# A change to a kernel

A Trainium2 kernel in raw Bass. Each change is traced through the code before it is run; then its result is given, and at the end why.

## The inputs

From the reference program:

~~~python
kernel_name = 'mk_sandwich_d2_jaxref_r8_e8e8c6'
~~~

The reference program's inputs, by name, type and shape:

~~~text
L0_attn_x: float32 [4, 512, 256]
L0_attn_W_in: float32 [1156, 256]
L0_attn_conv_w: float32 [640, 4]
L0_attn_conv_b: float32 [640]
L0_attn_A_log: float32 [4]
L0_attn_dt_bias: float32 [4]
L0_attn_D: float32 [4]
L0_attn_W_out: float32 [256, 512]
L0_ffn_W1: float32 [1024, 256]
L0_ffn_W2: float32 [256, 1024]
L0_ffn_W3: float32 [1024, 256]
L1_attn_memory: float32 [256, 128]
L1_attn_Wq: float32 [1024, 256]
L1_attn_Wk: float32 [1024, 128]
L1_attn_Wv: float32 [1024, 128]
L1_attn_Wo: float32 [256, 1024]
L1_attn_log_beta: float32 [8]
L1_attn_g_state: float32 [256]
L1_attn_b_state: float32 [256]
L1_attn_g_mem: float32 [128]
L1_attn_b_mem: float32 [128]
L1_ffn_ln1_w: float32 [256]
L1_ffn_ln2_w: float32 [256]
L1_ffn_kv_d_w: float32 [256, 64]
L1_ffn_q_d_w: float32 [256, 64]
L1_ffn_k_u_w: float32 [64, 128]
L1_ffn_v_u_w: float32 [64, 256]
L1_ffn_q_u_w: float32 [64, 128]
L1_ffn_rope_k_w: float32 [256, 128]
L1_ffn_rope_q_w: float32 [64, 128]
L1_ffn_o_w: float32 [256, 256]
L1_ffn_sh_gate: float32 [256, 128]
L1_ffn_sh_up: float32 [256, 128]
L1_ffn_sh_down: float32 [128, 256]
L1_ffn_r_gate: float32 [7, 256, 128]
L1_ffn_r_up: float32 [7, 256, 128]
L1_ffn_r_down: float32 [7, 128, 256]
L1_ffn_router_w: float32 [256, 7]
L1_ffn_router_b: float32 [7]
~~~

## The kernel

This version passes the check below. Parts that the changes do not touch are left out, as marked.

~~~python
from contextlib import ExitStack
import itertools
import numpy as np
import concourse.bass as bass
from concourse import mybir
F32 = mybir.dt.float32
BF16 = mybir.dt.bfloat16
ALU = mybir.AluOpType
ACT = mybir.ActivationFunctionType
AX = mybir.AxisListType
P = 128
B, S, D = 4, 512, 256
TPB = S // P
TILES = B * TPB
KD = D // P
DI, DS, NH0 = 512, 64, 4
DCONV = 4
CJ = NH0 + 2
WIN = 2 * DI + 2 * DS + NH0
HID = 1024
HT = HID // P
NHM, NMEM, MD = 8, 256, 128
KN = NMEM // P
STEPS = 3
NHA, HDA, LAT = 16, 16, 64
NG = 4
# ... lines 27 to 30 left out
VEC = {}
# ... lines 32 to 37 left out
NVEC = _at
def at(i, per, n):
    return i * per + n
def norm_stats(dve, src, stats, mv):
    dve.bn_stats(stats, src)
    dve.drain()
    return dve.bn_aggr(mv, stats)
def load_block(nc, T):
    with nc.Block() as block:
        @block.gpsimd
        def _(pool):
            pool.memset(T["half_neg"][:], -0.5)
            pool.memset(T["eps"][:], EPS)
            pool.memset(T["eps_ssm"][:], EPS_SSM)
# ... lines 52 to 59 left out
def layer0_block(nc, T, dram):
    X, ident, tri, vec, w_in, w_out = (T[n] for n in ("X", "ident", "tri", "vec", "w_in", "w_out"))
    w1, w3, had, fly = (T[n] for n in ("w1", "w3", "had", "fly"))
    w2h = T["w2"]
    col = lambda name: vec[:, VEC[name][0]:VEC[name][1]]
    sems = []
    with ExitStack() as ctx:
        def sb(name, shape, dt=F32):
            return ctx.enter_context(nc.sbuf_tensor(name, shape, dt))
        def sem(name):
            sems.append(nc.alloc_semaphore(name=name))
# ... lines 71 to 85 stand in the diff
        expn = sb("m_expn", [P, TPB * NH0])
        den = sb("m_den", [P, TPB * NH0])
        zz = sb("m_zz", [P, TPB * NH0])
        zsq = sb("m_zsq", [P, TPB * NH0])
# ... lines 90 to 97 stand in the diff
        cs_k = sb("m_cs_k", [P, NH0])
        seg = sb("m_seg", [P, NH0, P])
        left = sb("m_left", [P, NH0])
# ... lines 101 to 111 stand in the diff
        ysq = sb("m_ysq", [P, DI])
        ms = sb("m_ms", [P, 1])
        ms_eps = sb("m_ms_eps", [P, 1])
        rms = sb("m_rms", [P, 1])
        yz = sb("m_yz", [P, DI])
        yzT = sb("m_yzT", [P, DI // P, P])
        ostats = sb("m_ostats", [P, 6])
        omv = sb("m_omv", [P, 2])
# ... lines 120 to 139 stand in the diff
            "proj_done", "conv_in_ready", "conv_ready", "silu_ready"))
        dt_done, z_done, z_ready = sem("m_dt_done"), sem("m_z_done"), sem("m_z_ready")
        a_ready, nabs_ready, expn_ready, dA_ready = (sem("m_" + n) for n in (
            "a_ready", "nabs_ready", "expn_ready", "dA_ready"))
        xt_in_psum, xt_ready, bc_in_psum, cb_ready, cs_done, seg_ready, exp_ready = (sem("m_" + n) for n in (
            "xt_in_psum", "xt_ready", "bc_in_psum", "cb_ready", "cs_done", "seg_ready", "exp_ready"))
        xd_ready, xds_ready, W_ready, y_done, st_done, state_ready, yv_ready = (sem("m_" + n) for n in (
            "xd_ready", "xds_ready", "W_ready", "y_done", "st_done", "state_ready", "yv_ready"))
        ms_ready, rms_ready, yz_ready, yzT_in_psum, yzT_ready, o_done, omv_ready, ors_ready, x_ready = (
            sem("m_" + n) for n in ("ms_ready", "rms_ready", "yz_ready", "yzT_in_psum", "yzT_ready", "o_done",
                                    "omv_ready", "ors_ready", "x_ready"))
        fly_ready, had_done, w2h_ready = sem("f_fly_ready"), sem("f_had_done"), sem("f_w2h_ready")
        f_mv_ready, f_rstd_ready, f_xn_ready = sem("f_mv_ready"), sem("f_rstd_ready"), sem("f_xn_ready")
        f_xnT_in_psum, f_xnT_ready = sem("f_xnT_in_psum"), sem("f_xnT_ready")
        gate_done, up_done, gate_ready, hidden_ready = (sem("f_" + n) for n in (
            "gate_done", "up_done", "gate_ready", "hidden_ready"))
        f_o_done, f_omv_ready, f_ors_ready, f_x_ready = (sem("f_" + n) for n in (
            "o_done", "omv_ready", "ors_ready", "x_ready"))
        block = ctx.enter_context(nc.Block())
        def tap(j, k):
            n = P if j < NH0 else DS
            return vec[0:n, VEC["conv_w"][0] + j * DCONV + k:VEC["conv_w"][0] + j * DCONV + k + 1]
        def heads(ap):
            return ap.unsqueeze(2).to_broadcast([ap.shape[0], NH0, P])
        def z_bank(t):
# ... lines 165 to 176 stand in the diff
            for name in LOAD_SMALL:
                sp.dma_start(T[name][:], dram[name]).then_inc(T["s_small"], 16)
            for name in LOAD_SSM:
                sp.dma_start(T[name][:], dram[name]).then_inc(T["s_ssm"], 16)
            sp.dma_start(X[:, TPB:, :], dram["x"][:, TPB:, :]).then_inc(T["s_xs"], 16)
            for name in LOAD_FFN:
                sp.dma_start(T[name][:], dram[name]).then_inc(T["s_ffn"], 16)
            for name in LOAD_MEM:
                sp.dma_start(T[name], dram[name]).then_inc(T["s_mem"], 16)
        @block.vector
        def _(dve):
# ... lines 188 to 204 left out
            def f_row_stats(f):
                dve.wait_ge(x_ready, at(f, TPB, TPB))
                for t in range(TPB):
                    dve.bn_stats(f_stats[:, t, :], X[:, f * TPB + t, :])
                dve.drain()
                for t in range(TPB):
                    last = dve.bn_aggr(f_mv[:, t, :], f_stats[:, t, :])
                last.then_inc(f_mv_ready, 1)
            def f_normed_rows(f):
                dve.wait_ge(f_rstd_ready, f + 1)
                dve.wait_ge(xnT_in_psum, min(f + 2, B))
                for t in range(TPB):
                    last = dve.tensor_scalar(xn[:, t, :], X[:, f * TPB + t, :], f_mv[:, t, 0:1], f_rstd[:, t:t + 1],
                                             ALU.subtract, ALU.mult)
                last.then_inc(f_xn_ready, 1)
# ... lines 220 to 227 left out
            def steps(b):
# ... lines 229 to 251 left out
                dve.tensor_copy(dA_rep[:], dA[:].unsqueeze(2).to_broadcast([P, TPB * NH0, P])).then_inc(dA_ready, 1)
            def convolve(b, *js):
                for j in js:
                    n = P if j < NH0 else DS
                    dve.wait_ge(conv_in_ready, at(b, CJ, j + 1))
# ... lines 257 to 262 left out
            def hide(f, *js):
                for j in js:
                    if f < 0:
                        continue
                    if f == 0 and j == 0:
# ... lines 268 to 285 stand in the diff
            def chunk_sums(b, t):
# ... lines 287 to 329 left out
            def cycle(b):
# ... lines 331 to 374 left out
                f_out(f, 2)
                chunk_out(b, 2)
                f_stats_out(f, 3)
# ... lines 378 to 384 stand in the diff
            dve.wait_ge(a_ready, 1)
# ... lines 386 to 396 stand in the diff
            four = lambda ap: ap.rearrange("p (h q) -> p h q", h=NH0)
            def row_rstd(b):
                pool.wait_ge(mv_ready, b + 1)
                pool.tensor_tensor(var_eps[:], mv[:, :, 1], T["eps"][:, 0:TPB], ALU.add)
                pool.drain()
                pool.tensor_tensor(rstd[:], var_eps[:], T["half_neg"][:, 0:TPB], ALU.pow).then_inc(rstd_ready, 1)
            def f_row_rstd(f):
                pool.wait_ge(f_mv_ready, f + 1)
                pool.tensor_tensor(f_var_eps[:], f_mv[:, :, 1], T["eps"][:, 0:TPB], ALU.add)
                pool.drain()
                pool.tensor_tensor(f_rstd[:], f_var_eps[:], T["half_neg"][:, 0:TPB], ALU.pow).then_inc(f_rstd_ready, 1)
# ... lines 408 to 426 left out
                pool.tensor_tensor(rms[:], ms_eps[:], T["half_neg"][:, 0:1], ALU.pow).then_inc(rms_ready, 1)
            def out_rstd(b, t):
                pool.wait_ge(omv_ready, at(b, TPB, t + 1))
                pool.tensor_tensor(ove[:], omv[:, 1:2], T["eps"][:, 0:1], ALU.add)
                pool.drain()
                pool.tensor_tensor(ors[:], ove[:], T["half_neg"][:, 0:1], ALU.pow).then_inc(ors_ready, 1)
            def f_out_rstd(f, t):
                if f < 0:
                    return
                pool.wait_ge(f_omv_ready, at(f, TPB, t + 1))
                pool.tensor_tensor(f_ove[:, t:t + 1], f_omv[:, t, 1:2], T["eps"][:, 0:1], ALU.add)
                pool.drain()
                pool.tensor_tensor(f_ors[:, t:t + 1], f_ove[:, t:t + 1], T["half_neg"][:, 0:1],
                                   ALU.pow).then_inc(f_ors_ready, 1)
            def cycle(b):
                f, more = b - 1, b + 1 < B
# ... lines 443 to 454 left out
                f_out_rstd(f, 1)
                out_rstd(b, 1)
                gate_rms(b, 3)
                f_out_rstd(f, 2)
# ... lines 459 to 465 stand in the diff
            pool.wait_ge(xn_ready, 1)
            src, to, span = T["w2"], T["fly"], 1
            while span < HT:
                a = src[:].rearrange("p (g two h) d -> p g two (h d)", two=2, h=span)
                o = to[:].rearrange("p (g two h) d -> p g two (h d)", two=2, h=span)
                pool.tensor_tensor(o[:, :, 0, :], a[:, :, 0, :], a[:, :, 1, :], ALU.add)
                last = pool.tensor_tensor(o[:, :, 1, :], a[:, :, 0, :], a[:, :, 1, :], ALU.subtract)
                if 2 * span < HT:
                    pool.drain()
                src, to, span = to, src, 2 * span
# ... lines 476 to 483 stand in the diff
            act.activation(neg_a[:], col("A_log"), ACT.Exp).then_inc(a_ready, 1)
            def columns(b):
                act.wait_ge(xnT_in_psum, b + 1)
                for k in range(KD):
                    last = act.activation(xnT[:, k, :], bank[CS + k][:], ACT.Copy)
                last.then_inc(xnT_ready, 1)
            def f_columns(f):
                act.wait_ge(f_xnT_in_psum, f + 1)
                for k in range(KD):
                    last = act.activation(f_xnT[:, k, :], bank[F_GATE + k][:], ACT.Copy)
                last.then_inc(f_xnT_ready, 1)
            def steps(b):
                act.wait_ge(nabs_ready, b + 1)
                act.activation(expn[:], nabs[:], ACT.Exp).then_inc(expn_ready, 1)
            def conv_columns(b, *js):
                for j in js:
# ... lines 500 to 502 left out
                    act.activation(conv[0:n, j, :], bank[conv_bank(j)][0:n, :], ACT.Identity, scale=tap(j, DCONV - 1),
                                   bias=vec[0:n, VEC["conv_b"][0] + j:VEC["conv_b"][0] + j + 1]).then_inc(conv_in_ready, 1)
            def conv_silu(b, *js):
                for j in js:
                    n = P if j < NH0 else DS
                    act.wait_ge(conv_ready, at(b, CJ, j + 1))
                    act.activation(conv[0:n, j, :], conv[0:n, j, :], ACT.Silu).then_inc(silu_ready, 1)
            def z_silu(b, *ts):
                for t in ts:
                    act.wait_ge(z_done, at(b, TPB, t + 1))
                    act.activation(zs[:, t, :], bank[z_bank(t)][:], ACT.Silu).then_inc(z_ready, 1)
            def open_gate(f, *js):
                for j in js:
                    if f < 0:
                        continue
# ... lines 518 to 524 stand in the diff
                    act.wait_ge(xds_ready, at(b, TPB, t - 1))
                act.activation(xt[:, t % 2, :], bank[TURN][:], ACT.Copy).then_inc(xt_ready, 1)
            def chunk_decay(b, t):
# ... lines 528 to 535 left out
                act.activation(ecs[:, t % 2], bank[CS][0:DS, :].rearrange("p (h q) -> p h q", h=NH0),
                               ACT.Exp).then_inc(exp_ready, 1)
# ... lines 538 to 545 left out
            def weights(b, j):
# ... lines 547 to 549 left out
                act.activation(w2h[:, 2 * j:2 * j + 2, :], bank[j % 2][:], ACT.Copy,
                               scale=float(HID) ** -0.5).then_inc(w2h_ready, 1)
            def cycle(b):
                f, more = b - 1, b + 1 < B
# ... lines 554 to 594 left out
                if more:
                    columns(b + 1)
# ... lines 597 to 604 stand in the diff
            def columns(b):
                pe.wait_ge(xn_ready, b + 1)
                for k in range(KD):
                    for t in range(TPB):
                        last = pe.transpose(bank[CS + k][:, t * P:(t + 1) * P], xn[:, t, k * P:(k + 1) * P], ident[:])
                last.then_inc(xnT_in_psum, 1)
            def f_columns(f):
                pe.wait_ge(f_xn_ready, f + 1)
                if f:
                    pe.wait_ge(f_x_ready, at(f, TPB, 0))
                for k in range(KD):
                    for t in range(TPB):
                        last = pe.transpose(bank[F_GATE + k][:, t * P:(t + 1) * P], xn[:, t, k * P:(k + 1) * P], ident[:])
                last.then_inc(f_xnT_in_psum, 1)
# ... lines 619 to 637 left out
            def project_z(b, *ts):
                for t in ts:
                    pe.wait_ge(conv_in_ready, at(b, CJ, t + 3))
# ... lines 641 to 644 left out
            def f_pair(f, *js):
                for j in js:
                    if f < 0:
                        continue
# ... lines 649 to 668 stand in the diff
                if t == 0:
# ... lines 670 to 679 stand in the diff
                if j == 0:
                    pe.wait_ge(fly_ready, 1)
                elif j >= 2:
                    pe.wait_ge(w2h_ready, j - 1)
                pe.matmul(bank[j % 2][:], had[:], fly[:, 2 * j:2 * j + 2, :], start=True, stop=True).then_inc(had_done, 1)
            def chunk_front(b, t):
                cols = slice(t * P, (t + 1) * P)
                if t == 0:
                    pe.wait_ge(dA_ready, b + 1)
                    pe.wait_ge(silu_ready, at(b, CJ, CJ))
# ... lines 690 to 748 left out
            def cycle(b):
                f, more = b - 1, b + 1 < B
# ... lines 751 to 782 left out
                if more:
                    columns(b + 1)
                chunk_out(b, 3)
            columns(0)
# ... lines 787 to 808 stand in the diff
        rstd = sb("w_rstd", [P, KN])
        mn = sb("w_mn", [P, KN, MD])
        mnT = sb("w_mnT", [P, NMEM])
# ... lines 812 to 893 stand in the diff
FIRST_SLOT, LAST_SLOT = -3, TILES * STEPS - 1 + 9
NPAIR = NHM // 2
PASSES = 4
LANES = 4
UNITS = TILES * STEPS
TOP = 8
# ... lines 900 to 904 left out
        self.first, self.last = self.step == 0, self.step == STEPS - 1
def memory_block(nc, T):
    X, ident, vec, G1, G2, G3 = (T[n] for n in ("X", "ident", "vec", "G1", "G2", "G3"))
    col = lambda name, k: vec[:, VEC[name][0] + k:VEC[name][0] + k + 1]
    with ExitStack() as ctx:
        def sb(name, shape, dt=F32):
            return ctx.enter_context(nc.sbuf_tensor(name, shape, dt))
        def sem(name):
            return ctx.enter_context(nc.semaphore("r_" + name))
        bank = ctx.enter_context(nc.psum_tensor("r_bank", [P, 8, 512], F32))
# ... lines 915 to 917 left out
        big = NHM * NMEM
# ... lines 919 to 925 left out
        room = sb("r_room", [P, LANES, NHM, TOP])
# ... lines 927 to 938 left out
        stats = sb("r_stats", [P, LANES, 6])
        mv = sb("r_mv", [P, LANES, 2])
        var2 = sb("r_var2", [P, LANES])
        rstd = sb("r_rstd", [P, LANES])
        xn = sb("r_xn", [P, 2, D])
# ... lines 944 to 952 left out
        stats_ready, rstd_ready, xn_ready, xnT_in_psum, xnT_ready = (sem(n) for n in (
            "stats_ready", "rstd_ready", "xn_ready", "xnT_in_psum", "xnT_ready"))
# ... lines 955 to 964 left out
        out_done, ostats_ready, ors_ready, x_ready = (sem(n) for n in ("out_done", "ostats_ready", "ors_ready", "x_ready"))
# ... lines 966 to 1096 left out
                pool.tensor_tensor(rstd[:, a.lane:a.lane + 1], v, T["half_neg"][:, 0:1], ALU.pow).then_inc(rstd_ready, 1)
# ... lines 1098 to 1170 left out
                pool.tensor_tensor(ove[:], omv[:, 1:2], T["eps"][:, 0:1], ALU.add)
                pool.drain()
                pool.tensor_tensor(ors[:], ove[:], T["half_neg"][:, 0:1], ALU.pow).then_inc(ors_ready, 1)
# ... lines 1174 to 1296 left out
            def transpose(a, *pairs):
                if not a.live:
                    return
                for p in pairs:
                    if a.m * NPAIR + p >= 2:
                        pe.wait_ge(wT_ready, of_unit(a, NPAIR, p - 1))
                    for _ in range(WARM[p]):
                        pe.matmul(bank[:, TB + p % 2, 0:NMEM], ident[:], G1[:, 0, 0, :], start=True, stop=True)
                    pe.wait_ge(dve_weights, of_unit(a, len(DVE_HEADS), sum(h <= 2 * p + 1 for h in DVE_HEADS)))
                    if any(h // 2 == p for h in ACT_HEADS):
                        pe.wait_ge(act_weights, of_unit(a, len(ACT_HEADS), sum(h <= 2 * p + 1 for h in ACT_HEADS)))
                    for i in range(4):
                        h, piece = 2 * p + i // KN, i % KN
                        last = pe.transpose(bank[:, TB + p % 2, i * P:(i + 1) * P], u[a.lane][:, h, piece * P:(piece + 1) * P],
                                            ident[:])
                    last.then_inc(wT_in_psum, 1)
# ... lines 1313 to 1335 left out
def experts_block(nc, T, out):
    X, ident, vec = T["X"], T["ident"], T["vec"]
    kvq_d, k_pe, q_pe, q_rot, rk_pe, rk_rot = (T[n] for n in ("kvq_d", "k_pe", "q_pe", "q_rot", "rk_pe", "rk_rot"))
    cos_t, sin_t, v_u, o_w = (T[n] for n in ("cos_t", "sin_t", "v_u", "o_w"))
    router, before = T["router"], T["before"]
    gate, up, down = T["gate"], T["up"], T["down"]
    col = lambda name, k: vec[:, VEC[name][0] + k:VEC[name][0] + k + 1]
    HA = HDA + 1
    SLOT = 32
# ... lines 1345 to 1351 left out
    P_COLS = 10 * P
    PARTS = [("k", 0), ("q", 0), ("q", 1), ("k", 1), ("q", 2), ("q", 3)]
# ... lines 1354 to 1377 left out
    with ExitStack() as ctx:
        def sb(name, shape, dt=F32):
            return ctx.enter_context(nc.sbuf_tensor(name, shape, dt))
        def sem(name):
            return ctx.enter_context(nc.semaphore(name))
        banks = ctx.enter_context(nc.psum_tensor("e_banks", [P, 8, 512], F32))
        bank = [banks[:, i, :] for i in range(8)]
        LOOK, TURN, GATE, UP = 0, 4, 6, 7
        stats = sb("e_stats", [P, TPB, 6])
        ostats = sb("e_ostats", [P, TPB, 6])
        mv = sb("e_mv", [P, TPB, 2])
        rstd = sb("e_rstd", [P, TPB])
# ... lines 1390 to 1394 left out
        h_rows = [sb(f"e_h_rows{i}", [P, TPB, D]) for i in range(2)]
        xr = sb("e_xr", [P, TPB, D])
        xT = sb("e_xT", [P, KD, S])
        hT = sb("e_hT", [P, KD, S])
# ... lines 1399 to 1410 stand in the diff
            PT.append(turned[:, c0:c0 + 4 * (TPB - kb) * P].rearrange("p (j q) -> p j q", j=4))
        OT = sb("e_OT", [P, S])
        den = sb("e_den", [P, TPB, 4, 1])
        AO = sb("e_AO", [P, TPB, D])
        AOT = sb("e_AOT", [P, KD, S])
        act_gate = sb("e_act_gate", [P, 2, S])
        squares = act_gate[:].rearrange("p a (t d) -> p (a t) d", d=D)
        hidden = AOT
# ... lines 1419 to 1440 left out
        def gate_bank(b, e):
            return GATE if b + 1 < B or e % 2 == 0 else 0
        def up_bank(b, e):
            return UP if b + 1 < B or e % 2 == 0 else 1
# ... lines 1445 to 1539 left out
            def hide(b, e):
                dve.wait_ge(R["up_done"], at(b, NEXP, e + 1))
                dve.wait_ge(R["gated"], at(b, NEXP, e + 1))
                dve.tensor_tensor(hidden[:, e % 2, :], bank[up_bank(b, e)], act_gate[:, e % 2, :],
                                  ALU.mult).then_inc(R["hidden"], 1)
# ... lines 1545 to 1782 left out
            def open_gate(b, e):
                act.wait_ge(R["gate_done"], at(b, NEXP, e + 1))
                if e >= 2:
                    act.wait_ge(R["hidden"], at(b, NEXP, e - 1))
                act.activation(act_gate[:, e % 2, :], bank[gate_bank(b, e)], ACT.Tanh, scale=0.5).then_inc(R["act_gate"], 1)
# ... lines 1788 to 2086 left out
LOAD_SSM = ("w_in", "w_out")
LOAD_FFN = ("w1", "w3", "w2", "had")
LOAD_MEM = ("memory", "wq", "wk", "wv", "wo")
# ... lines 2090 to 2092 left out
def program(nc, dram, shapes, out, upto=4):
    T = {}
    def place(ctx, names):
        for name in names:
            T[name] = ctx.enter_context(nc.sbuf_tensor(name, list(shapes[name]), F32))
    with ExitStack() as keep:
        for name in ("s_x", "s_xs", "s_small", "s_ssm", "s_ffn", "s_mem", "s_moe", "s_exp", "s_out"):
            T[name] = keep.enter_context(nc.semaphore(name))
        T["X"] = keep.enter_context(nc.sbuf_tensor("X", [P, TILES, D], F32))
        for name in ("half_neg", "eps", "eps_ssm"):
            T[name] = keep.enter_context(nc.sbuf_tensor(name, [P, 2 * NHM], F32))
        place(keep, LOAD_SMALL)
        widths = [int(np.prod(shapes[name][1:])) for name in LOAD_MEM]
        T["mem_arena"] = keep.enter_context(nc.sbuf_tensor("mem_arena", [P, sum(widths)], F32))
# ... lines 2107 to 2128 stand in the diff
            @block.sync
            def _(sp):
                if upto < 4:
                    for b in range(B):
                        sp.dma_start(out.rearrange("b (t p) d -> p b t d", p=P)[:, b],
                                     T["X"][:, b * TPB:(b + 1) * TPB, :]).then_inc(T["s_out"], 16)
                sp.wait_ge(T["s_out"], 16 * B)
                sp.wait_ge(T["s_mem"], 16 * len(LOAD_MEM))
# ... lines 2137 to 2140 left out
def shape_constants():
    f = np.float32
    ident = np.eye(P, dtype=f)
# ... lines 2144 to 2159 left out
    before = np.zeros((P, NR, NEXP), f)
# ... lines 2161 to 2166 left out
def lay_out(i):
# ... lines 2168 to 2171 left out
    vec = np.zeros((P, NVEC), np.float32)
# ... lines 2173 to 2200 left out
    def pack(w, first, swap=False, paired=False):
# ... lines 2202 to 2249 left out
~~~

## The check

Each version is built for the chip and then run in the instruction-level simulator with its race detector on. The run must end, and the outputs must be finite and agree with the reference within bounds. A version can fail by a data race, a semaphore race, a deadlock, NaN or inf, wrong values, a read of memory that it has not written, or a refusal by the build. The simulator fills memory that was never written with NaN and refuses most reads of bytes that still belong to an earlier tile. The race detector takes semaphore waits and drains, with what follows from them, as order. Queue order serves between TensorE's matmuls and transposes, except in the row-tile case below; on another engine it does not order a compute instruction's write after an earlier compute instruction's read, whatever the distance. It also counts as data races, when nothing orders them, two engines on one PSUM bank and 32-partition quadrant, reads included; two matmuls from different row tiles of one tiling mode into one bank and quadrant; and two Pool instructions in which different Q7 cores both read or both write the same 16 partitions, the cores being counted from each operand's start partition. A wait on an engine's compute instruction covers its earlier compute instructions. Most reads of SBUF or PSUM bytes last written under another tensor's name are refused, padding included.

## Change 1, to the kernel above

~~~diff
--- before.py
+++ after.py
@@ -71,15 +71,23 @@
             return sems[-1]
         bank = [ctx.enter_context(nc.psum_tensor(f"m_bank{i}", [P, 512], F32)) for i in range(8)]
         F_GATE, F_UP, CS, BC, TURN, Y, ST, O = range(8)
+        room = T["arena"]
+        conv = room[:, 0:CJ * S].rearrange("p (j s) -> p j s", j=CJ)
+        at0 = CJ * S
+        zs = room[:, at0:at0 + TPB * DI].rearrange("p (t d) -> p t d", t=TPB)
+        at0 += TPB * DI
+        dA_rep = room[:, at0:at0 + TPB * NH0 * P].rearrange("p (r q) -> p r q", q=P)
+        at0 += TPB * NH0 * P
+        xt, xd, xds, skip, W = (room[:, at0 + i * 2 * DI:at0 + (i + 1) * 2 * DI].rearrange("p (t d) -> p t d", t=2)
+                                for i in range(5))
+        W = W.rearrange("p t (h q) -> p t h q", h=NH0)
         stats = sb("m_stats", [P, TPB, 6])
         mv = sb("m_mv", [P, TPB, 2])
         var_eps = sb("m_var_eps", [P, TPB])
         rstd = sb("m_rstd", [P, TPB])
-        xn = sb("m_xn", [P, TPB, D])
+        xn = T["m_xn"]
         xnT = sb("m_xnT", [P, KD, S])
         conv_in = sb("m_conv_in", [P, CJ, S + DCONV - 1])
-        conv = sb("m_conv", [P, CJ, S])
-        zs = sb("m_zs", [P, TPB, DI])
         neg_a = sb("m_neg_a", [P, NH0])
         dt_raw = sb("m_dt_raw", [P, TPB, NH0])
         nabs = sb("m_nabs", [P, TPB * NH0])
@@ -90,8 +98,6 @@
         poly = sb("m_poly", [P, TPB * NH0])
         dt = sb("m_dt", [P, TPB, NH0])
         dA = sb("m_dA", [P, TPB * NH0])
-        dA_rep = sb("m_dA_rep", [P, TPB * NH0, P])
-        xt = sb("m_xt", [P, 2, DI])
         Bt = sb("m_Bt", [P, 2, DS])
         CBm = sb("m_CBm", [P, P])
         diag = sb("m_diag", [P, NH0, P])
@@ -101,11 +107,7 @@
         decay = sb("m_decay", [P, NH0, P])
         el = sb("m_el", [P, NH0])
         ecs = sb("m_ecs", [DS, 2, NH0, P])
-        W = sb("m_W", [P, 2, NH0, P])
-        xd = sb("m_xd", [P, 2, DI])
         dst = sb("m_dst", [P, NH0])
-        xds = sb("m_xds", [P, 2, DI])
-        skip = sb("m_skip", [P, 2, DI])
         Ce = sb("m_Ce", [DS, 2, NH0, P])
         state = sb("m_state", [DS, DI])
         yv = sb("m_yv", [P, DI])
@@ -120,20 +122,20 @@
         ove = sb("m_ove", [P, 1])
         ors = sb("m_ors", [P, 1])
         onorm = sb("m_onorm", [P, D])
-        f_stats = sb("f_stats", [P, TPB, 6])
-        f_mv = sb("f_mv", [P, TPB, 2])
-        f_var_eps = sb("f_var_eps", [P, TPB])
-        f_rstd = sb("f_rstd", [P, TPB])
-        f_xnT = sb("f_xnT", [P, KD, S])
-        act_gate = sb("f_act_gate", [P, 2, S])
-        half = sb("f_hidden", [P, HT // 2, S])
+        f_stats = T["f_stats"]
+        f_mv = T["f_mv"]
+        f_var_eps = T["f_var_eps"]
+        f_rstd = T["f_rstd"]
+        f_xnT = T["f_xnT"]
+        act_gate = T["f_act_gate"]
+        half = T["f_hidden"]
         fly_s = fly[:].rearrange("p (j two) d -> p j (two d)", two=2)
         hidden = [fly_s[:, j, :] if j < HT // 2 else half[:, j - HT // 2, :] for j in range(HT)]
-        f_ostats = sb("f_ostats", [P, 6])
-        f_omv = sb("f_omv", [P, TPB, 2])
-        f_ove = sb("f_ove", [P, TPB])
-        f_ors = sb("f_ors", [P, TPB])
-        f_onorm = sb("f_onorm", [P, D])
+        f_ostats = T["f_ostats"]
+        f_omv = T["f_omv"]
+        f_ove = T["f_ove"]
+        f_ors = T["f_ors"]
+        f_onorm = T["f_onorm"]
         mv_ready, rstd_ready, xn_ready = sem("m_mv_ready"), sem("m_rstd_ready"), sem("m_xn_ready")
         xnT_in_psum, xnT_ready = sem("m_xnT_in_psum"), sem("m_xnT_ready")
         proj_done, conv_in_ready, conv_ready, silu_ready = (sem("m_" + n) for n in (
@@ -165,12 +167,6 @@
             return (CS, BC, Y, ST)[t]
         def conv_bank(j):
             return (Y, ST, CS, BC, Y, ST)[j]
-        def gate_bank(f, j):
-            return F_GATE if f + 1 < B or j % 2 == 0 else 2
-        def up_bank(f, j):
-            return F_UP if f + 1 < B or j % 2 == 0 else 3
-        def out_bank(f, t):
-            return t % 2 if f + 1 < B else 4 + t
         @block.sync
         def _(sp):
             sp.dma_start(X[:, 0:TPB, :], dram["x"][:, 0:TPB, :]).then_inc(T["s_x"], 16)
@@ -268,18 +264,18 @@
                         dve.wait_ge(had_done, HT // 2)
                     dve.wait_ge(up_done, at(f, HT, j + 1))
                     dve.wait_ge(gate_ready, at(f, HT, j + 1))
-                    dve.tensor_tensor(hidden[j], bank[up_bank(f, j)][:], act_gate[:, j % 2, :],
+                    dve.tensor_tensor(hidden[j], bank[F_UP][:], act_gate[:, j % 2, :],
                                       ALU.mult).then_inc(hidden_ready, 1)
             def f_stats_out(f, t):
                 if f < 0:
                     return
                 dve.wait_ge(f_o_done, at(f, TPB, t + 1))
-                norm_stats(dve, bank[out_bank(f, t)][:, 0:D], f_ostats[:], f_omv[:, t, :]).then_inc(f_omv_ready, 1)
+                norm_stats(dve, bank[t % 2][:, 0:D], f_ostats[:], f_omv[:, t, :]).then_inc(f_omv_ready, 1)
             def f_out(f, t):
                 if f < 0:
                     return
                 dve.wait_ge(f_ors_ready, at(f, TPB, t + 1))
-                dve.tensor_scalar(f_onorm[:], bank[out_bank(f, t)][:, 0:D], f_omv[:, t, 0:1], f_ors[:, t:t + 1],
+                dve.tensor_scalar(f_onorm[:], bank[t % 2][:, 0:D], f_omv[:, t, 0:1], f_ors[:, t:t + 1],
                                   ALU.subtract, ALU.mult)
                 dve.drain()
                 dve.tensor_tensor(X[:, f * TPB + t, :], X[:, f * TPB + t, :], f_onorm[:], ALU.add).then_inc(f_x_ready, 1)
@@ -378,7 +374,8 @@
                 chunk_stats(b, 3)
                 f_out(f, 3)
                 chunk_out(b, 3)
-                f_row_stats(b)
+                if more:
+                    f_row_stats(b)
             row_stats(0)
             normed_rows(0)
             dve.wait_ge(T["s_small"], 16 * len(LOAD_SMALL))
@@ -386,11 +383,6 @@
             dve.tensor_scalar(neg_a[:], neg_a[:], -1.0, None, ALU.mult)
             for b in range(B):
                 cycle(b)
-            f_normed_rows(B - 1)
-            hide(B - 1, *range(HT))
-            for t in range(TPB):
-                f_stats_out(B - 1, t)
-                f_out(B - 1, t)
         @block.gpsimd
         def _(pool):
             skip_h = col("skip")
@@ -459,7 +451,8 @@
                 out_rstd(b, 2)
                 f_out_rstd(f, 3)
                 out_rstd(b, 3)
-                f_row_rstd(b)
+                if more:
+                    f_row_rstd(b)
             row_rstd(0)
             pool.wait_ge(T["s_small"], 16 * len(LOAD_SMALL))
             pool.wait_ge(T["s_ffn"], 16 * len(LOAD_FFN))
@@ -476,8 +469,6 @@
             last.then_inc(fly_ready, 1)
             for b in range(B):
                 cycle(b)
-            for t in range(TPB):
-                f_out_rstd(B - 1, t)
         @block.scalar
         def _(act):
             act.wait_ge(T["s_small"], 16 * len(LOAD_SMALL))
@@ -518,7 +509,7 @@
                     act.wait_ge(gate_done, at(f, HT, j + 1))
                     if j >= 2:
                         act.wait_ge(hidden_ready, at(f, HT, j - 1))
-                    act.activation(act_gate[:, j % 2, :], bank[gate_bank(f, j)][:], ACT.Silu).then_inc(gate_ready, 1)
+                    act.activation(act_gate[:, j % 2, :], bank[F_GATE][:], ACT.Silu).then_inc(gate_ready, 1)
             def chunk_rows(b, t):
                 act.wait_ge(xt_in_psum, at(b, TPB, t + 1))
                 if t >= 2:
@@ -597,8 +588,6 @@
             columns(0)
             for b in range(B):
                 cycle(b)
-            f_columns(B - 1)
-            open_gate(B - 1, *range(HT))
         @block.tensor
         def _(pe):
             pe.wait_ge(T["s_small"], 16 * len(LOAD_SMALL))
@@ -649,20 +638,16 @@
                     hs = slice(j * P, (j + 1) * P)
                     if j == 0:
                         pe.wait_ge(f_xnT_ready, f + 1)
-                    elif f + 1 < B:
+                    else:
                         pe.wait_ge(gate_ready, at(f, HT, j))
-                    elif j >= 2:
-                        pe.wait_ge(gate_ready, at(f, HT, j - 1))
                     for k in range(KD):
-                        last = pe.matmul(bank[gate_bank(f, j)][:], w1[:, k, hs], f_xnT[:, k, :], start=k == 0,
+                        last = pe.matmul(bank[F_GATE][:], w1[:, k, hs], f_xnT[:, k, :], start=k == 0,
                                          stop=k == KD - 1)
                     last.then_inc(gate_done, 1)
-                    if f + 1 < B and j:
+                    if j:
                         pe.wait_ge(hidden_ready, at(f, HT, j))
-                    elif j >= 2:
-                        pe.wait_ge(hidden_ready, at(f, HT, j - 1))
                     for k in range(KD):
-                        last = pe.matmul(bank[up_bank(f, j)][:], w3[:, k, hs], f_xnT[:, k, :], start=k == 0,
+                        last = pe.matmul(bank[F_UP][:], w3[:, k, hs], f_xnT[:, k, :], start=k == 0,
                                          stop=k == KD - 1)
                     last.then_inc(up_done, 1)
             def f_rows(f, t):
@@ -670,10 +655,10 @@
                     pe.wait_ge(hidden_ready, at(f, HT, HT))
                     if f == 0:
                         pe.wait_ge(w2h_ready, HT // 2)
-                elif t >= 2 and f + 1 < B:
+                elif t >= 2:
                     pe.wait_ge(f_x_ready, at(f, TPB, t - 1))
                 for j in range(HT):
-                    last = pe.matmul(bank[out_bank(f, t)][:, 0:D], hidden[j][:, t * P:(t + 1) * P], w2h[:, j, :],
+                    last = pe.matmul(bank[t % 2][:, 0:D], hidden[j][:, t * P:(t + 1) * P], w2h[:, j, :],
                                      start=j == 0, stop=j == HT - 1)
                 last.then_inc(f_o_done, 1)
             def weights(j):
@@ -787,22 +772,23 @@
             pe.wait_ge(T["s_ssm"], 16 * len(LOAD_SSM))
             for b in range(B):
                 cycle(b)
-            pe.wait_ge(x_ready, at(B, TPB, 0))
-            f_columns(B - 1)
-            f_pair(B - 1, *range(HT))
-            for t in range(TPB):
-                f_rows(B - 1, t)
     return sems
-def memory_weights_block(nc, T):
-    memory, wq, wk, wv, wo, ident, vec, G1, G2, G3 = (T[n] for n in (
-        "memory", "wq", "wk", "wv", "wo", "ident", "vec", "G1", "G2", "G3"))
+def join_block(nc, T):
+    X, ident, vec, w1, w3, fly, G1, G2, G3 = (T[n] for n in ("X", "ident", "vec", "w1", "w3", "fly", "G1", "G2", "G3"))
+    memory, wq, wk, wv, wo = (T[n] for n in ("memory", "wq", "wk", "wv", "wo"))
+    w2h = T["w2"]
+    xn, f_stats, f_mv, f_var_eps, f_rstd, f_xnT, act_gate, half, f_ostats, f_omv, f_ove, f_ors, f_onorm = (T[n] for n in (
+        "m_xn", "f_stats", "f_mv", "f_var_eps", "f_rstd", "f_xnT", "f_act_gate", "f_hidden", "f_ostats", "f_omv", "f_ove",
+        "f_ors", "f_onorm"))
     col = lambda name: vec[:, VEC[name][0]:VEC[name][1]]
+    first = (B - 1) * TPB
     with ExitStack() as ctx:
         def sb(name, shape, dt=F32):
             return ctx.enter_context(nc.sbuf_tensor(name, shape, dt))
         def sem(name):
             return ctx.enter_context(nc.semaphore(name))
         bank = [ctx.enter_context(nc.psum_tensor(f"w_bank{i}", [P, 512], F32)) for i in range(8)]
+        F_GATE, F_UP, KEYS, VALUES, G_AT = 0, 2, 4, 6, 4
         stats = sb("w_stats", [P, KN, 6])
         mv = sb("w_mv", [P, KN, 2])
         var_eps = sb("w_var_eps", [P, KN])
@@ -812,82 +798,224 @@
         beta = sb("w_beta", [P, NHM])
         KT = sb("w_KT", [P, NHM, NMEM])
         VT = sb("w_VT", [P, NHM, NMEM])
+        fly_s = fly[:].rearrange("p (j two) d -> p j (two d)", two=2)
+        hidden = [fly_s[:, j, :] if j < HT // 2 else half[:, j - HT // 2, :] for j in range(HT)]
         mv_ready, rstd_ready, mn_ready, mnT_in_psum, mnT_ready, beta_ready, half_beta, kv_done, kt_ready, vt_ready = (
             sem("w_" + n) for n in ("mv_ready", "rstd_ready", "mn_ready", "mnT_in_psum", "mnT_ready", "beta_ready",
                                     "half_beta", "kv_done", "kt_ready", "vt_ready"))
         g_done, act_out, dve_out = sem("w_g_done"), sem("w_act_out"), sem("w_dve_out")
+        f_mv_ready, f_rstd_ready, f_xn_ready, f_xnT_in_psum, f_xnT_ready = (
+            sem("j_" + n) for n in ("f_mv_ready", "f_rstd_ready", "f_xn_ready", "f_xnT_in_psum", "f_xnT_ready"))
+        gate_done, up_done, gate_ready, hidden_ready, o_done, omv_ready, ors_ready, x_ready = (
+            sem("j_" + n) for n in ("gate_done", "up_done", "gate_ready", "hidden_ready", "o_done", "omv_ready", "ors_ready",
+                                    "x_ready"))
         products = [(G, h) for h in range(NHM) for G in (G1, G2, G3)]
         block = ctx.enter_context(nc.Block())
+        def kv_bank(j, kind):
+            return (KEYS if kind == "k" else VALUES) + j % 2
+        def g_bank(n):
+            return G_AT + n % 4
+        def out_bank(t):
+            return t
         @block.vector
         def _(dve):
-            dve.wait_ge(T["s_mem"], 16 * len(LOAD_MEM))
-            for r in range(KN):
-                dve.bn_stats(stats[:, r, :], memory[:, r, :])
-            dve.drain()
-            for r in range(KN):
-                last = dve.bn_aggr(mv[:, r, :], stats[:, r, :])
-            last.then_inc(mv_ready, 1)
-            dve.wait_ge(rstd_ready, 1)
-            for r in range(KN):
-                last = dve.tensor_scalar(mn[:, r, :], memory[:, r, :], mv[:, r, 0:1], rstd[:, r:r + 1], ALU.subtract,
-                                         ALU.mult)
-            last.then_inc(mn_ready, 1)
-            dve.wait_ge(beta_ready, 1)
-            dve.tensor_scalar(beta[:], beta[:], 0.5, None, ALU.mult).then_inc(half_beta, 1)
-            for j in range(NHM // 2):
+            def f_row_stats():
+                for t in range(TPB):
+                    dve.bn_stats(f_stats[:, t, :], X[:, first + t, :])
+                dve.drain()
+                for t in range(TPB):
+                    last = dve.bn_aggr(f_mv[:, t, :], f_stats[:, t, :])
+                last.then_inc(f_mv_ready, 1)
+            def f_normed_rows():
+                dve.wait_ge(f_rstd_ready, 1)
+                for t in range(TPB):
+                    last = dve.tensor_scalar(xn[:, t, :], X[:, first + t, :], f_mv[:, t, 0:1], f_rstd[:, t:t + 1],
+                                             ALU.subtract, ALU.mult)
+                last.then_inc(f_xn_ready, 1)
+            def memory_stats():
+                dve.wait_ge(T["s_mem"], 16 * len(LOAD_MEM))
+                for r in range(KN):
+                    dve.bn_stats(stats[:, r, :], memory[:, r, :])
+                dve.drain()
+                for r in range(KN):
+                    last = dve.bn_aggr(mv[:, r, :], stats[:, r, :])
+                last.then_inc(mv_ready, 1)
+            def memory_rows():
+                dve.wait_ge(rstd_ready, 1)
+                for r in range(KN):
+                    last = dve.tensor_scalar(mn[:, r, :], memory[:, r, :], mv[:, r, 0:1], rstd[:, r:r + 1], ALU.subtract,
+                                             ALU.mult)
+                last.then_inc(mn_ready, 1)
+                dve.wait_ge(beta_ready, 1)
+                dve.tensor_scalar(beta[:], beta[:], 0.5, None, ALU.mult).then_inc(half_beta, 1)
+            def hide(j):
+                dve.wait_ge(up_done, j + 1)
+                dve.wait_ge(gate_ready, j + 1)
+                dve.tensor_tensor(hidden[j], bank[F_UP + j % 2][:], act_gate[:, j % 2, :], ALU.mult).then_inc(hidden_ready, 1)
+            def memory_values(j):
                 dve.wait_ge(kv_done, 2 * j + 2)
-                dve.tensor_copy(VT[:, 2 * j:2 * j + 2, :], bank[2 * j + 1][:]).then_inc(vt_ready, 1)
-            for n, (G, h) in enumerate(products):
-                if n % 2:
-                    dve.wait_ge(g_done, n + 1)
-                    dve.tensor_copy(G[:, h, :, :], bank[n % 8][:]).then_inc(dve_out, 1)
+                dve.tensor_copy(VT[:, 2 * j:2 * j + 2, :], bank[kv_bank(j, "v")][:]).then_inc(vt_ready, 1)
+            def product(n):
+                G, h = products[n]
+                dve.wait_ge(g_done, n + 1)
+                dve.tensor_copy(G[:, h, :, :], bank[g_bank(n)][:]).then_inc(dve_out, 1)
+            def f_stats_out(t):
+                dve.wait_ge(o_done, t + 1)
+                norm_stats(dve, bank[out_bank(t)][:, 0:D], f_ostats[:], f_omv[:, t, :]).then_inc(omv_ready, 1)
+            def f_out(t):
+                dve.wait_ge(ors_ready, t + 1)
+                dve.tensor_scalar(f_onorm[:], bank[out_bank(t)][:, 0:D], f_omv[:, t, 0:1], f_ors[:, t:t + 1],
+                                  ALU.subtract, ALU.mult)
+                dve.drain()
+                dve.tensor_tensor(X[:, first + t, :], X[:, first + t, :], f_onorm[:], ALU.add).then_inc(x_ready, 1)
+            f_row_stats()
+            memory_stats()
+            f_normed_rows()
+            memory_rows()
+            memory_values(0)
+            hide(0)
+            memory_values(1)
+            hide(1)
+            memory_values(2)
+            hide(2)
+            memory_values(3)
+            for j in range(3, HT):
+                hide(j)
+                product(2 * j - 5)
+            for t in range(TPB):
+                f_stats_out(t)
+                product(11 + 2 * t)
+                f_out(t)
+            for n in range(19, len(products), 2):
+                product(n)
         @block.gpsimd
         def _(pool):
+            half_neg, eps = T["half_neg"], T["eps"]
+            pool.wait_ge(f_mv_ready, 1)
+            pool.tensor_tensor(f_var_eps[:], f_mv[:, :, 1], eps[:, 0:TPB], ALU.add)
+            pool.drain()
+            pool.tensor_tensor(f_rstd[:], f_var_eps[:], half_neg[:, 0:TPB], ALU.pow).then_inc(f_rstd_ready, 1)
             pool.wait_ge(mv_ready, 1)
-            pool.tensor_tensor(var_eps[:], mv[:, :, 1], T["eps"][:, 0:KN], ALU.add)
+            pool.tensor_tensor(var_eps[:], mv[:, :, 1], eps[:, 0:KN], ALU.add)
             pool.drain()
-            pool.tensor_tensor(rstd[:], var_eps[:], T["half_neg"][:, 0:KN], ALU.pow).then_inc(rstd_ready, 1)
+            pool.tensor_tensor(rstd[:], var_eps[:], half_neg[:, 0:KN], ALU.pow).then_inc(rstd_ready, 1)
+            for t in range(TPB):
+                pool.wait_ge(omv_ready, t + 1)
+                pool.tensor_tensor(f_ove[:, t:t + 1], f_omv[:, t, 1:2], eps[:, 0:1], ALU.add)
+                pool.drain()
+                pool.tensor_tensor(f_ors[:, t:t + 1], f_ove[:, t:t + 1], half_neg[:, 0:1], ALU.pow).then_inc(ors_ready, 1)
         @block.scalar
         def _(act):
-            act.activation(beta[:], col("log_beta"), ACT.Exp).then_inc(beta_ready, 1)
-            act.wait_ge(mnT_in_psum, 1)
-            act.activation(mnT[:], bank[0][:, 0:NMEM], ACT.Identity, scale=col("g_mem"),
-                           bias=col("b_mem")).then_inc(mnT_ready, 1)
-            act.wait_ge(half_beta, 1)
-            for j in range(NHM // 2):
+            def memory_keys(j):
+                if j == 0:
+                    act.wait_ge(half_beta, 1)
                 act.wait_ge(kv_done, 2 * j + 1)
                 for i in range(2):
-                    last = act.activation(KT[:, 2 * j + i, :], bank[2 * j][:, i * NMEM:(i + 1) * NMEM], ACT.Copy,
+                    last = act.activation(KT[:, 2 * j + i, :], bank[kv_bank(j, "k")][:, i * NMEM:(i + 1) * NMEM], ACT.Copy,
                                           scale=beta[:, 2 * j + i:2 * j + i + 1])
                 last.then_inc(kt_ready, 1)
-            for n, (G, h) in enumerate(products):
-                if n % 2 == 0:
-                    act.wait_ge(g_done, n + 1)
-                    act.activation(G[:, h, :, :], bank[n % 8][:], ACT.Copy).then_inc(act_out, 1)
+            def open_gate(j):
+                act.wait_ge(gate_done, j + 1)
+                if j >= 2:
+                    act.wait_ge(hidden_ready, j - 1)
+                act.activation(act_gate[:, j % 2, :], bank[F_GATE + j % 2][:], ACT.Silu).then_inc(gate_ready, 1)
+            def product(n):
+                G, h = products[n]
+                act.wait_ge(g_done, n + 1)
+                act.activation(G[:, h, :, :], bank[g_bank(n)][:], ACT.Copy).then_inc(act_out, 1)
+            act.activation(beta[:], col("log_beta"), ACT.Exp).then_inc(beta_ready, 1)
+            act.wait_ge(f_xnT_in_psum, 1)
+            for k in range(KD):
+                last = act.activation(f_xnT[:, k, :], bank[F_GATE + k][:], ACT.Copy)
+            last.then_inc(f_xnT_ready, 1)
+            act.wait_ge(mnT_in_psum, 1)
+            act.activation(mnT[:], bank[KEYS][:, 0:NMEM], ACT.Identity, scale=col("g_mem"),
+                           bias=col("b_mem")).then_inc(mnT_ready, 1)
+            open_gate(0)
+            memory_keys(0)
+            open_gate(1)
+            memory_keys(1)
+            open_gate(2)
+            memory_keys(2)
+            open_gate(3)
+            memory_keys(3)
+            for j in range(4, HT):
+                product(2 * j - 8)
+                open_gate(j)
+            for n in range(8, len(products), 2):
+                product(n)
         @block.tensor
         def _(pe):
-            pe.wait_ge(mn_ready, 1)
-            for r in range(KN):
-                last = pe.transpose(bank[0][:, r * P:(r + 1) * P], mn[:, r, :], ident[:])
-            last.then_inc(mnT_in_psum, 1)
-            pe.wait_ge(mnT_ready, 1)
-            for j in range(NHM // 2):
-                for w, b in ((wk, 2 * j), (wv, 2 * j + 1)):
+            def pair(j):
+                hs = slice(j * P, (j + 1) * P)
+                if j >= 2:
+                    pe.wait_ge(gate_ready, j - 1)
+                for k in range(KD):
+                    last = pe.matmul(bank[F_GATE + j % 2][:], w1[:, k, hs], f_xnT[:, k, :], start=k == 0, stop=k == KD - 1)
+                last.then_inc(gate_done, 1)
+                if j >= 2:
+                    pe.wait_ge(hidden_ready, j - 1)
+                for k in range(KD):
+                    last = pe.matmul(bank[F_UP + j % 2][:], w3[:, k, hs], f_xnT[:, k, :], start=k == 0, stop=k == KD - 1)
+                last.then_inc(up_done, 1)
+            def keys_and_values(j):
+                if j >= 2:
+                    pe.wait_ge(kt_ready, j - 1)
+                    pe.wait_ge(vt_ready, j - 1)
+                for w, kind in ((wk, "k"), (wv, "v")):
                     for i in range(2):
                         h = 2 * j + i
-                        last = pe.matmul(bank[b][:, i * NMEM:(i + 1) * NMEM], w[:, h * P:(h + 1) * P], mnT[:],
+                        last = pe.matmul(bank[kv_bank(j, kind)][:, i * NMEM:(i + 1) * NMEM], w[:, h * P:(h + 1) * P], mnT[:],
                                          start=True, stop=True)
                     last.then_inc(kv_done, 1)
-            pe.wait_ge(kt_ready, NHM // 2)
-            pe.wait_ge(vt_ready, NHM // 2)
-            for n, (G, h) in enumerate(products):
-                if n >= 8:
-                    pe.wait_ge(dve_out if n % 2 else act_out, (n - 8) // 2 + 1)
+            def product(n):
+                G, h = products[n]
+                if n == 0:
+                    pe.wait_ge(kt_ready, NHM // 2)
+                    pe.wait_ge(vt_ready, NHM // 2)
+                elif n >= 4:
+                    pe.wait_ge(dve_out if n % 2 else act_out, (n - 4) // 2 + 1)
                 for piece in range(2):
                     lhs = (wq if G is G1 else VT)[:, h, piece * P:(piece + 1) * P]
                     rhs = wo[:, h, :] if G is G3 else KT[:, h, :]
-                    last = pe.matmul(bank[n % 8][:, piece * NMEM:(piece + 1) * NMEM], lhs, rhs, start=True, stop=True)
+                    last = pe.matmul(bank[g_bank(n)][:, piece * NMEM:(piece + 1) * NMEM], lhs, rhs, start=True, stop=True)
                 last.then_inc(g_done, 1)
+            def f_rows(t):
+                if t == 0:
+                    pe.wait_ge(hidden_ready, HT)
+                for j in range(HT):
+                    last = pe.matmul(bank[out_bank(t)][:, 0:D], hidden[j][:, t * P:(t + 1) * P], w2h[:, j, :],
+                                     start=j == 0, stop=j == HT - 1)
+                last.then_inc(o_done, 1)
+            pe.wait_ge(f_xn_ready, 1)
+            for k in range(KD):
+                for t in range(TPB):
+                    last = pe.transpose(bank[F_GATE + k][:, t * P:(t + 1) * P], xn[:, t, k * P:(k + 1) * P], ident[:])
+            last.then_inc(f_xnT_in_psum, 1)
+            pe.wait_ge(mn_ready, 1)
+            for r in range(KN):
+                last = pe.transpose(bank[KEYS][:, r * P:(r + 1) * P], mn[:, r, :], ident[:])
+            last.then_inc(mnT_in_psum, 1)
+            pe.wait_ge(f_xnT_ready, 1)
+            pair(0)
+            pe.wait_ge(mnT_ready, 1)
+            keys_and_values(0)
+            pair(1)
+            keys_and_values(1)
+            pair(2)
+            keys_and_values(2)
+            pair(3)
+            keys_and_values(3)
+            for j in range(4, HT):
+                pair(j)
+                product(2 * j - 8)
+                product(2 * j - 7)
+            for t in range(TPB):
+                f_rows(t)
+                product(8 + 2 * t)
+                product(9 + 2 * t)
+            for n in range(16, len(products)):
+                product(n)
 WARM = (1, 1, 1, 1)
 DVE_HEADS = (0, 1, 2, 3, 4, 5, 6, 7)
 ACT_HEADS = ()
@@ -1399,12 +1527,17 @@
         lat = sb("e_lat", [P, S])
         part_a = sb("e_part_a", [P, 2, S])
         part_b = sb("e_part_b", [P, 2, S])
-        KT = sb("e_KT", [P, NG // 2, S])
-        QT = sb("e_QT", [P, NG, S])
-        V = sb("e_V", [P, TPB, NHA, SLOT])
+        room = T["arena"]
+        rows_p = room[:, 0:4 * P_COLS].rearrange("p (j q) -> p j q", j=4)
+        at0 = 4 * P_COLS
+        KT = room[:, at0:at0 + NG // 2 * S].rearrange("p (g s) -> p g s", s=S)
+        at0 += NG // 2 * S
+        QT = room[:, at0:at0 + NG * S].rearrange("p (g s) -> p g s", s=S)
+        at0 += NG * S
+        seen = room[:, at0:at0 + 4 * S].rearrange("p (j s) -> p j s", s=S)
+        at0 += 4 * S
+        V = room[:, at0:at0 + TPB * NHA * SLOT].rearrange("p (t h c) -> p t h c", t=TPB, h=NHA)
         NM = sb("e_NM", [P, TPB, 4])
-        seen = sb("e_seen", [P, 4, S])
-        rows_p = sb("e_rows_p", [P, 4, P_COLS])
         turned = T["mem_arena"][:, 0:4 * P_COLS]
         PT = []
         for kb, c0 in enumerate((0, 16 * P, 28 * P, 36 * P)):
@@ -2107,22 +2240,27 @@
         for name, at0, width in zip(LOAD_MEM, itertools.accumulate(widths, initial=0), widths):
             view = T["mem_arena"][:, at0:at0 + width]
             T[name] = view.rearrange("p (a b) -> p a b", a=shapes[name][1]) if len(shapes[name]) == 3 else view
+        big = NHM * KN * NMEM
+        T["arena"] = keep.enter_context(nc.sbuf_tensor("arena", [P, 3 * big], F32))
         with ExitStack() as layer0:
-            place(layer0, ("w_in", "w_out") + LOAD_FFN)
+            place(layer0, LOAD_FFN)
             T["fly"] = layer0.enter_context(nc.sbuf_tensor("fly", [P, HT, D], F32))
-            load_block(nc, T)
-            if upto >= 1:
+            for name, shape in (("m_xn", (TPB, D)), ("f_stats", (TPB, 6)), ("f_mv", (TPB, 2)), ("f_var_eps", (TPB,)),
+                                ("f_rstd", (TPB,)), ("f_xnT", (KD, S)), ("f_act_gate", (2, S)),
+                                ("f_hidden", (HT // 2, S)), ("f_ostats", (6,)), ("f_omv", (TPB, 2)), ("f_ove", (TPB,)),
+                                ("f_ors", (TPB,)), ("f_onorm", (D,))):
+                T[name] = layer0.enter_context(nc.sbuf_tensor(name, [P, *shape], F32))
+            with ExitStack() as scan:
+                place(scan, LOAD_SSM)
+                load_block(nc, T)
                 done = layer0_block(nc, T, dram)
+            for i, pieces in enumerate((KD, KN, KN)):
+                T[f"G{i + 1}"] = T["arena"][:, i * big:(i + 1) * big].rearrange("p (h k n) -> p h k n", h=NHM, k=pieces)
+            nc.clear_and_free_semaphores(done)
+            join_block(nc, T)
         place(keep, LOAD_MOE + LOAD_EXP)
-        if upto >= 1:
-            nc.clear_and_free_semaphores(done)
         load_experts_block(nc, T, dram)
-        if upto >= 3:
-            with ExitStack() as memory:
-                for name, pieces in (("G1", KD), ("G2", KN), ("G3", KN)):
-                    T[name] = memory.enter_context(nc.sbuf_tensor(name, [P, NHM, pieces, NMEM], F32))
-                memory_weights_block(nc, T)
-                memory_block(nc, T)
+        memory_block(nc, T)
         if upto >= 4:
             experts_block(nc, T, out)
         with nc.Block() as block:
~~~

### Trace

1. Hunks in order.
- Layer 0: `conv`, `zs`, `dA_rep`, `xt`, `xd`, `xds`, `skip`, `W` become views of `T["arena"]`. `m_xn` and the `f_*` buffers come from `T`.
- Layer 0: the `gate_bank`, `up_bank` and `out_bank` helpers go. Banks are now F_GATE, F_UP and `t % 2`.
- Layer 0: the tail for `B - 1` leaves all four engines, and `f_row_stats` and `f_row_rstd` gain `if more`.
- `join_block` replaces `memory_weights_block` and interleaves the last feed-forward with the G products. Banks: gate 0-1, up 2-3, keys 4-5, values 6-7, products 4-7, outputs 0-3.
- Experts: `rows_p`, `KT`, `QT`, `seen`, `V` become arena views.
- `program`: adds the arena, moves `clear_and_free_semaphores(done)` ahead of `join_block`, and moves the expert loads after it.

2. Do the views fit? `big` = 8·2·256 = 4096, so the arena is 12288 floats.
- Layer 0: 3072 (conv) + 2048 (zs) = 5120, + 2048 (dA_rep) = 7168, + 5·1024 = 12288.
- Experts: 5120 (rows_p) + 1024 (KT) = 6144, + 2048 (QT) = 8192, + 2048 (seen) = 10240, + 4·16·32 = 2048 gives 12288.
- G1..G3: three of 4096.
All three end exactly at the edge and none overlaps inside itself. The arena replaces an equal volume in each phase (eight layer-0 tensors, three G tensors, five expert tensors), so peak space does not grow.

3. Names. Each arena user writes and reads under the name `arena`. `xn`, `f_xnT`, `f_hidden` and the others persist in the `layer0` stack over both blocks. `w2`, `w1`, `w3` and `fly` stay placed until after `join_block`, while `w_in` and `w_out` go with `scan`. Could stale arena bytes replace padding in `V`? The old `V` passed, so its readers touch only written elements.

4. Layer-0 tail. In cycle 3, `f` = 2 and `more` is false. DVE skips `f_row_stats(3)` and Pool skips `f_row_rstd(3)`, so the waiter and the increment leave together. PE loses `x_ready >= 16`; the end of the block stands between the last X write and join's `bn_stats`. The conditionals with `f + 1 < B` took their true branch for f ≤ 2, so the simplified waits equal the old ones.

5. Join, opening. DVE computes `f_mv`, Pool `f_rstd`, DVE `xn`. PE transposes into banks 0 and 1 after `f_xn_ready`, and ACT copies both before `f_xnT_ready`. `pair(0)` follows that wait. Memory transposes use bank 4, ACT reads it before `mnT_ready`, and `keys_and_values(0)` waits for that. Who covers the memory DMA? DVE waits `s_mem` at its full count before `memory_stats`, and PE's use of `wk`, `wv`, `wq` and `wo` follows `mn_ready`.

6. Gate and up banks. `pair(2)` rewrites bank 0 after `gate_ready >= 1` and bank 2 after `hidden_ready >= 1`. `pair(7)` waits for 6 and 6, the reads of j = 5. `open_gate(j)` waits `hidden_ready >= j - 1` before reusing `act_gate[j % 2]`. The counts match.

7. Keys and values. j = 2 uses banks 4 and 6 after `kt_ready >= 1` and `vt_ready >= 1`; j = 3 uses banks 5 and 7 after 2 and 2. Product 0 waits for 4 and 4, which empties all of 4-7. Product 4 waits `act_out >= 1` (product 0), 5 waits `dve_out >= 1` (product 1), 17 waits `dve_out >= 7` (product 13), and 23 waits `dve_out >= 10` (product 19). Each names the bank's previous reader.

8. Is there a cycle among the queues?
- DVE odd products: j = 3..7 gives 1, 3, 5, 7, 9; t = 0..3 gives 11, 13, 15, 17; the rest are 19, 21, 23.
- ACT: 0, 2, 4, 6 inside the gates, then 8..22.
- PE: 0,1 after pair 4 up to 6,7 after pair 7, then 8..15 in the rows, then 16..23.
DVE `hide(3)`, `product(1)`: PE reaches product 1 after `pair(4)`, which needs hidden 3, and hides 0..2 are done. Product 0 needs `vt_ready` 4; `memory_values(3)` precedes `hide(3)`. `product(5)` on DVE comes after `hide(5)`; PE reaches it after `pair(6)`, which needs hidden 5. `product(9)` follows `hide(7)`, and `f_rows(0)` needs hidden 8. DVE `product(17)` comes before `f_out(3)`; PE needs only `dve_out` 7 for it, with no wait on X. No cycle forms.

9. Output rows. `f_rows(0..3)` write banks 0-3. `hidden_ready >= 8` implies all gate reads (each `hide` waits `gate_ready`) and all up reads. Products stay in 4-7, so no bank is shared by two engines at once.

10. DVE reuse. Is `f_ostats` overwritten under its reader? The aggregate for t increments `omv_ready`, Pool answers with `ors_ready`, and `f_out(t)` waits for it before `bn_stats` of t + 1. Is `f_onorm` rewritten while t's add reads it? `norm_stats(t + 1)` holds a `dve.drain()` between them. `mv`, `rstd` and `beta` each pass through another engine's semaphore.

11. Semaphore clear. Layer 0's numbers are freed directly before join allocates its own. Formerly `load_experts_block` stood between. If a number is reused, could DVE's `f_mv_ready` increment precede the clear? The builder's clear and block entry are not printed, and the Trainium skill does not say. The old `memory_weights_block` released its semaphores and `memory_block` took new ones immediately after, so a release directly before an allocation occurs in the passing version, though by context exit rather than by this call. The question stays a residual risk; no printed line makes it a failure.

12. Expert loads. `place(keep, ...)` comes after the `layer0` stack closes and join's block has ended, so the DMAs do not overlap w1, fly or hidden in use. G views are read by `memory_block` after that; experts overwrite the arena only after the memory block ends.

13. Weighing. Space, bank counts, queue order and names all close. The riskiest new access is the product matmul into banks 4-7 after keys and values, closed by the `kt_ready` and `vt_ready` waits at `n == 0` and by `(n - 4) // 2 + 1` later. The moved clear is the one place that printed code does not settle. The forecast is a pass, with a semaphore race as the alternative.

Verdict before the run: it passes the check (chance of passing: 76 in 100).

### Result

The version failed with a semaphore race.

~~~text
SemaphoreRace: PE (I-3314) waits for semaphore $124 j_f_xn_ready >= 1 but is not ordered after Pool (I-3101) (cleared it to 0), which can make it false again: on hardware the wait may pass before that, after it, or never.
~~~

## Trying a fix

Step 11 left this open: its recycled number is `$124`, reused as `j_f_xn_ready`; Pool I-3101 is the clear that nothing orders before PE I-3314. A repair must order them; clearing where it stood, before `load_experts_block`, does, and gives join unfreed numbers.

~~~diff
--- before.py
+++ after.py
@@ -2257,7 +2257,7 @@
             for i, pieces in enumerate((KD, KN, KN)):
                 T[f"G{i + 1}"] = T["arena"][:, i * big:(i + 1) * big].rearrange("p (h k n) -> p h k n", h=NHM, k=pieces)
-            nc.clear_and_free_semaphores(done)
             join_block(nc, T)
         place(keep, LOAD_MOE + LOAD_EXP)
+        nc.clear_and_free_semaphores(done)
         load_experts_block(nc, T, dram)
         memory_block(nc, T)
~~~

Join now takes numbers that layer 0 does not hold, and `load_experts_block` again stands between the clear and the next block to allocate. Layer 0's 55 printed semaphores, join's 26 and the nine kept ones make 90 live, which should fit, though the blocks' own are not counted. Join's numbers return by context exit, as the old weights block's did. A second fault inside join remains possible, but its printed waits close. Chance of passing: 85 in 100.

The patched version passed the check.

The pass confirms that the clear's place was the fault, though the patched version was not run on a chip. It cures the race: `join_block` no longer takes numbers about to be zeroed. The patch does not order the clear before PE's wait, as the try said that a repair must: the clear now follows the join in the program, and the two no longer share a number. Whether `load_experts_block` orders the clear before later users of the freed numbers rests on its body, which is left out; the passing run reports no race there. Only the change's earlier clear is given up; layer 0's numbers stay held through the join. No other place needs mending.

## Why change 1 failed

The deciding rule is the race detector's: when a semaphore's number is reused, a new owner's wait that the clear can make false again must be ordered after the clear. Otherwise a count left by the previous owner can satisfy it, or the clear can erase a new increment. Before the change, `load_experts_block` stood between the clear and `memory_weights_block`, the next block printed that allocates.

A chip would be exposed too: the Trainium skill's architecture page says engines run in parallel and synchronize only through semaphores. A premature pass can give wrong operands, and an erased increment can leave a wait that never passes.

The trace in hindsight. Step 11 visited the right line but dropped it. It asked only whether an increment could precede the clear, naming `f_mv_ready`, and never whether a wait could pass on the old count. It then leaned on `memory_weights_block` followed by `memory_block`. Those semaphores come from `nc.semaphore` contexts, whereas layer 0's come from `nc.alloc_semaphore` and are zeroed by an explicit call. Step 11 named that difference and still took the likeness as support.

The printed code offered the test. The old order was clear, `load_experts_block`, `memory_weights_block`; the diff moved the middle block behind the join. PE's first instruction in the join is a wait with no earlier link to Pool inside that block, while `sems` holds layer 0's counted-up semaphores. Step 13 then ranked this open question below a pass.

The bank, space and queue counts in steps 2 and 6 to 9 hold, and the pass of the patched version bears them out.

To carry over. When a change moves a semaphore clear-and-free next to a block that allocates semaphores, check each engine's first wait on a possibly recycled number for an order after the clear. Ask both whether an increment can be erased and whether a stale count can satisfy the wait.
